# A change to a kernel

A Trainium2 kernel in raw Bass. Each change is traced through the code before it is run; then its result is given, and at the end why.

## The inputs

From the reference program:

~~~python
kernel_name = 'mk_decoder_postln_d1_seqx_r8_7aa371'
~~~

The reference program's inputs, by name, type and shape:

~~~text
x: float32 [2, 256, 256]
ctx_512: float32 [2, 512, 64]
L0_attn_Wq_down: float32 [64, 256]
L0_attn_bq_down: float32 [64]
L0_attn_Wkv_down: float32 [64, 256]
L0_attn_bkv_down: float32 [64]
L0_attn_Wq_up: float32 [128, 64]
L0_attn_bq_up: float32 [128]
L0_attn_Wk_up: float32 [128, 64]
L0_attn_bk_up: float32 [128]
L0_attn_Wv_up: float32 [256, 64]
L0_attn_bv_up: float32 [256]
L0_attn_Wo: float32 [256, 256]
L0_attn_bo: float32 [256]
L0_xattn_Wq: float32 [2048, 256]
L0_xattn_w_kc_q: float32 [16, 128, 192]
L0_xattn_w_kc_kv: float32 [16, 128, 64]
L0_xattn_W_qr: float32 [16, 192, 64]
L0_xattn_W_kr: float32 [16, 64, 64]
L0_xattn_Wo: float32 [256, 2048]
L0_ffn_gate: float32 [8, 256]
L0_ffn_expert_bias: float32 [8]
L0_ffn_w1: float32 [8, 128, 256]
L0_ffn_w2: float32 [8, 256, 128]
L0_ffn_w3: float32 [8, 128, 256]
L0_ffn_shared_w1: float32 [128, 256]
L0_ffn_shared_w2: float32 [256, 128]
L0_ffn_shared_w3: float32 [128, 256]
~~~

## The kernel

This version passes the check below. Parts that the changes do not touch are left out, as marked.

~~~python
from contextlib import ExitStack
import concourse.bass as bass
from concourse import mybir
F32 = mybir.dt.float32
F32R = mybir.dt.float32r
BF16 = mybir.dt.bfloat16
ACT = mybir.ActivationFunctionType
ALU = mybir.AluOpType
AX = mybir.AxisListType
P = 128
D = 256
T = 512
NT = T // P
SEQ = 256
NH = 16
HD = 16
NQUAD = NH // 4
NPAIR = NH // 2
LK = 512
DC = 64
NKC = LK // P
NE = 8
EPS = 1e-5
KROWS = 3 * HD
NUNIT = 2 * NPAIR
NGRP = 2 * NQUAD
ALAG = 2
LAG = 2
NQ = 2 * LAG + 1
def decoder_layer(nc, x, ctx, Wq_down, bq_down, Wkv_down, bkv_down, Wq_up, bq_up, Wk_up, bk_up, Wv_up,
# ... lines 31 to 33 left out
    with stack:
        def sb(name, shape, dt=F32, scope=stack):
            return scope.enter_context(nc.sbuf_tensor(name, shape, dt))
        def sem(name):
            return stack.enter_context(nc.semaphore(name))
        cx = ExitStack()
        rs = sb("rs", [P, T], scope=cx)
        wos_nat = sb("wos_nat", [P, 2, D], scope=cx)
        lat = sb("lat", [P, T], scope=cx)
        rtmp = sb("rtmp", [P, 2, T], scope=cx)
# ... lines 44 to 49 left out
        cx.close()
        probs = sb("probs", [P, 2, NKC, 512])
        ident = sb("ident", [P, P])
        identb = sb("identb", [P, P], BF16)
# ... lines 54 to 59 stand in the diff
        xT = x1T
        M_sb = sb("M_sb", [P, 2, NPAIR, P])
# ... lines 62 to 68 stand in the diff
        rstd = sb("rstd", [P, 3, NT, 2])
        early = ExitStack()
        ca = ExitStack()
        dense = sb("dense", [P, 2, 2, T], scope=ca)
        dhi = sb("dhi", [P, 2, 2, T], F32R, scope=ca)
        dlo = sb("dlo", [P, 2, 2, T], F32R, scope=ca)
        rc = sb("rc", [P, T], scope=ca)
        ca.close()
# ... lines 77 to 86 stand in the diff
        wq = sb("wq", [P, NH, D], scope=early)
        wcq = sb("wcq", [P, NH, 192], scope=early)
        wqr0 = sb("wqr0", [P, NH, DC], scope=early)
# ... lines 90 to 96 stand in the diff
        bo_row = sb("bo_row", [P, D], scope=early)
# ... lines 98 to 111 stand in the diff
        x2 = sb("x2", [P, NT, D], scope=late)
        x2T = sb("x2T", [P, 2, T], scope=late)
        y = sb("y", [P, NT, D], scope=late)
        xe = sb("xe", [P, 2, NE, 2, SEQ], BF16, scope=late)
        xs = sb("xs", [P, 4, 2, D], BF16, scope=late)
        sil = sb("sil", [P, 2, SEQ], scope=late)
        hid = sb("hid", [P, 2, SEQ], BF16, scope=late)
# ... lines 119 to 125 stand in the diff
        psums = sb("psums", [P, 2, 512], scope=late)
        xrcp = sb("xrcp", [P, 2, SEQ], scope=late)
        w1n = sb("w1n", [P, NE, D], BF16, scope=late)
        w3n = sb("w3n", [P, NE, D], BF16, scope=late)
        w2n = sb("w2n", [P, 2, NE, P], BF16, scope=late)
        w13T = sb("w13T", [P, NE, 2, 2, P], BF16, scope=late)
        sw13n = sb("sw13n", [P, 2, D], scope=late)
        sw2n = sb("sw2n", [P, 2, P], scope=late)
        sw13T = sb("sw13T", [P, 2, 2, P], scope=late)
        sw2T = sb("sw2T", [P, D], scope=late)
        gate_n = sb("gate_n", [NE, D], scope=late)
        gateT = sb("gateT", [P, 2, NE], scope=late)
        ebias = sb("ebias", [P, NE], scope=late)
        before = sb("before", [P, NE, NE], scope=late)
        gexp = sb("gexp", [P, NT, NE], scope=late)
        gsc = sb("gsc", [P, 4, NT, NE], scope=late)
        cmp = sb("cmp", [P, 2, NT, NE, NE], scope=late)
        late.close()
        ps = stack.enter_context(nc.psum_tensor("ps", [P, 8, 512], F32))
# ... lines 145 to 148 left out
        ld_bias = sem("ld_bias")
        ld_rope = sem("ld_rope")
        ld_rows = sem("ld_rows")
        ld_kv = sem("ld_kv")
        ld_wkr = sem("ld_wkr")
# ... lines 154 to 160 stand in the diff
        wd_ps = sem("wd_ps")
        wd_sb = sem("wd_sb")
# ... lines 163 to 172 left out
        half_sb = sem("half_sb")
        rot_tmp = sem("rot_tmp")
# ... lines 175 to 177 left out
        v_init = sem("v_init")
        hi_sb = sem("hi_sb")
        lo_sb = sem("lo_sb")
        scratch_w = [sem(f"scratch_w{h}") for h in range(2)]
        stack_ld = [sem(f"stack_ld{h}") for h in range(2)]
# ... lines 183 to 186 left out
        mT_ps = sem("mT_ps")
        mT_sb = sem("mT_sb")
        m_ld = [sem(f"m_ld{i}") for i in range(NGRP)]
# ... lines 190 to 203 left out
        WoT_out = sem("WoT_out")
        U_ps = sem("U_ps")
        U_out = sem("U_out")
        kv_rot = sem("kv_rot")
        kvT_ps = sem("kvT_ps")
        kvT_sb = sem("kvT_sb")
# ... lines 210 to 228 left out
        xm_sb = sem("xm_sb")
# ... lines 230 to 250 left out
        up_done = sem("up_done")
        sil_sb = sem("sil_sb")
# ... lines 253 to 259 stand in the diff
        @block.sync
        def _(sp):
            sp.dma_start(x_nat[:], x_rows).then_inc(ld_x, 16)
            sp.dma_start(wd_nat[0:DC, :], Wkv_down).then_inc(ld_down, 16)
            sp.dma_start(wd_nat[DC:P, :], Wq_down).then_inc(ld_down, 16)
# ... lines 265 to 273 stand in the diff
            sp.dma_start(wkr[DC:P, :, DC:P], kr[1]).then_inc(ld_wkr, 16)
            sp.dma_start(wqr0[:], W_qr[:, 0:P, :].rearrange("h q r -> q h r")).then_inc(ld_wqr, 16)
            qr = W_qr[:, P:192, :].rearrange("(p two) q r -> two q p r", two=2)
            sp.dma_start(wqr1[0:DC, :, :], qr[0]).then_inc(ld_wqr, 16)
            sp.dma_start(wqr1[DC:P, :, :], qr[1]).then_inc(ld_wqr, 16)
            def weights(g):
                hs = slice(4 * g, 4 * g + 4)
                sp.dma_start(wq[:, hs, :], xWq.rearrange("(h k) i -> k h i", k=P)[:, hs, :]).then_inc(ld_wg[g], 16)
                sp.dma_start(wcq[:, hs, :], w_kc_q.rearrange("h k q -> k h q")[:, hs, :]).then_inc(ld_wg[g], 16)
# ... lines 283 to 305 stand in the diff
            for i in range(NGRP):
                b, g = i // NQUAD, i % NQUAD
                sp.wait_ge(mT_sb, i + 1)
                for hh in range(4):
                    h = 4 * g + hh
                    r0 = 64 * (h % 2) + KROWS
                    sp.dma_start(QS[r0:r0 + 2, h // 2, b * SEQ:(b + 1) * SEQ].bitcast(F32),
                                 mT[2 * hh:2 * hh + 2, i % 2, :].bitcast(F32)).then_inc(m_ld[i], 16)
            sp.wait_ge(M_out, NPAIR)
            sp.wait_ge(U_out, NPAIR)
            sp.wait_ge(exp_sb, 4 * NGRP)
# ... lines 317 to 320 left out
            sp.dma_start(ebias[:], expert_bias.rearrange("(a e) -> a e", a=1).broadcast_to([P, NE])).then_inc(ld_sh, 16)
# ... lines 322 to 326 left out
        @block.gpsimd
        def _(pool):
            g = nc.gpsimd
            pool.dma_start(kv_raw[:], ctx.rearrange("b (j p) c -> p (b j) c", p=P)).then_inc(ld_kv, 16)
            pool.dma_start(kvc_sb[:], kv_c).then_inc(ld_kv, 16)
            pool.dma_start(kvs_sb[:], kv_s).then_inc(ld_kv, 16)
            g.memset(ident[:], 0.0).then_inc(consts, 1)
            pool.wait_ge(consts, 1)
# ... lines 335 to 345 stand in the diff
            g.memset(V1[:, :, :, HD:HD + 1], 1.0).then_inc(v_init, 1)
            pool.wait_ge(ld_wos, 16)
            for c in range(2):
                g.tensor_copy(WoP_nat[:, c, :, 0:HD],
                              wos_nat[:, c, :].rearrange("p (h r) -> p h r", r=HD)).then_inc(wop_pad, 1)
            g.memset(sel[:], 0.0).then_inc(consts, 1)
            pool.wait_ge(consts, 6)
            g.affine_select(out=sel[:].rearrange("p (g r) -> p g r", g=4), in_=sel[:].rearrange("p (g r) -> p g r", g=4),
                            pattern=[[-32, 4], [0, 32]], compare_op=ALU.not_equal, fill=1.0,
                            base=-HD, channel_multiplier=1).then_inc(consts, 1)
            g.tensor_copy(identb[:], ident[:]).then_inc(consts, 1)
            pool.wait_ge(ld_kv, 48)
            for b in range(2):
                bs = slice(NKC * b, NKC * b + NKC)
                H = DC // 2
                g.tensor_tensor(kv_tmp[:, bs, 0:H], kv_raw[:, bs, H:DC], kvs_sb[:, :, 0:H], ALU.mult).then_inc(kv_rot, 1)
                g.tensor_tensor(kv_tmp[:, bs, H:DC], kv_raw[:, bs, 0:H], kvs_sb[:, :, H:DC], ALU.mult).then_inc(kv_rot, 1)
                g.tensor_tensor(kv_dup[:, bs, 0, :], kv_raw[:, bs, :], kvc_sb[:], ALU.mult).then_inc(kv_rot, 1)
                pool.wait_ge(kv_rot, 5 * b + 3)
                g.tensor_tensor(kv_dup[:, bs, 0, :], kv_dup[:, bs, 0, :], kv_tmp[:, bs, :], ALU.add).then_inc(kv_rot, 1)
                pool.wait_ge(kv_rot, 5 * b + 4)
                g.tensor_copy(kv_dup[:, bs, 1, :], kv_dup[:, bs, 0, :]).then_inc(kv_rot, 1)
            pool.wait_ge(ld_rows, 32)
            pool.wait_ge(xT_ps, 2)
            for t in range(NT):
                g.tensor_tensor(x_nat[:, t, :], x_nat[:, t, :], bo_row[:], ALU.add).then_inc(xbo, 1)
# ... lines 372 to 379 left out
            pool.wait_ge(exp_sb, 4 * NGRP)
            pool.wait_ge(M_out, NPAIR)
            pool.wait_ge(U_out, NPAIR)
# ... lines 383 to 388 left out
            g.affine_select(out=before[:], in_=before[:], pattern=[[1, NE], [-1, NE]], compare_op=ALU.is_gt, fill=0.0,
                            base=0, channel_multiplier=0).then_inc(const2, 1)
            for n in range(NUNIT + LAG - 1):
                m = n - LAG
                if m >= 0:
                    s = m % 2
                    pool.wait_ge(xexp_sb, NKC * m + 2)
# ... lines 396 to 398 left out
                    for kc in range(2, NKC):
                        pool.wait_ge(xexp_sb, NKC * m + kc + 1)
# ... lines 401 to 406 left out
                if n == NPAIR + LAG + 2:
                    reciprocal_root(1, 0)
                if n == NPAIR + LAG + 3:
                    reciprocal_root(1, 1)
            reciprocal_root(1, 2)
            reciprocal_root(1, 3)
# ... lines 413 to 418 stand in the diff
                return ps[:, k, :]
            pe.wait_ge(consts, 2)
            pe.wait_ge(ld_x, 16)
            for c in range(2):
                for t in range(NT):
                    mm = pe.transpose(ps[:, c, t * P:(t + 1) * P], x_nat[:, t, c * P:(c + 1) * P], ident[:])
                mm.then_inc(xT_ps, 1)
            pe.wait_ge(ld_down, 32)
            for c in range(2):
                mm = pe.transpose(ps[:, 2, c * P:(c + 1) * P], wd_nat[:, c * P:(c + 1) * P], ident[:])
            mm.then_inc(wd_ps, 1)
            pe.wait_ge(ld_up, 48)
            pe.transpose(ps[:, 3, 0:P], wu_nat[:], ident[:])
            for c in range(2):
                mm = pe.transpose(ps[0:DC, 3, P + c * P:2 * P + c * P], wv_nat[:, c, :], ident[:])
# ... lines 434 to 441 left out
            for g in range(4):
                for c in range(2):
                    mm = pe.transpose(ps[:, 4 + g // 2, (g % 2) * D + c * P:(g % 2) * D + (c + 1) * P],
                                      WoP_nat[:, c, 4 * g:4 * g + 4, :].rearrange("p h r -> p (h r)"), ident[:])
# ... lines 446 to 448 left out
            for kq in range(2):
                rows = slice(DC * kq, DC * kq + DC)
                pe.matmul(bank(2 * kq), WuT[rows, :], lat[rows, :], start=True, stop=True).then_inc(up_ps, 1)
                for s in range(2):
                    mm = pe.matmul(ps[DC * s:DC * s + DC, 2 * kq + 1, :], WuT[rows, DC * (1 - s):DC * (1 - s) + DC],
# ... lines 454 to 459 left out
            mm.then_inc(v_ps, 1)
            pe.wait_ge(ld_wkr, 32)
# ... lines 462 to 474 stand in the diff
                n = 4 * i + j
                if n == 0:
# ... lines 477 to 483 stand in the diff
                    h = 4 * g + hp + 2 * k
                    r0 = 64 * (h % 2)
                    mm = pe.matmul(ps[:, n % 2, k * SEQ:(k + 1) * SEQ], QS[r0:r0 + KROWS, h // 2, t * P:(t + 1) * P],
                                   KS[r0:r0 + KROWS, h // 2, b * SEQ:(b + 1) * SEQ], start=True, stop=True)
# ... lines 488 to 494 stand in the diff
                mm.then_inc(mT_ps, 1)
            def attn_exp(i, j):
                b, g = i // NQUAD, i % NQUAD
                h = 4 * g + j
                n = 4 * i + j
                r0 = 64 * (h % 2)
                if j == 0:
                    pe.wait_ge(m_ld[i], 64)
                if n >= 2:
                    pe.wait_ge(exp_sb, n - 1)
                for kc in range(2):
                    mm = pe.matmul(ps[:, 2 + n % 2, kc * SEQ:(kc + 1) * SEQ],
                                   KS[r0:r0 + KROWS + 2, h // 2, b * SEQ + kc * P:b * SEQ + (kc + 1) * P],
                                   QS[r0:r0 + KROWS + 2, h // 2, b * SEQ:(b + 1) * SEQ], start=True, stop=True)
                mm.then_inc(exp_ps, 1)
            def attn_pv(i):
                b, g = i // NQUAD, i % NQUAD
# ... lines 512 to 526 left out
            def attn_proj(t, o, gs):
                pe.wait_ge(cn_sb, NQUAD * (t // 2 + 1))
# ... lines 529 to 532 left out
            def normed_T(k, src, t, bank_no):
                pe.wait_ge(norm_sb[k], t + 1)
                for c in range(2):
                    mm = pe.transpose(ps[:, bank_no, c * P:(c + 1) * P], src[:, t, c * P:(c + 1) * P], ident[:])
# ... lines 537 to 551 left out
                                   start=True, stop=True)
                mm.then_inc(C_ps, 1)
# ... lines 554 to 560 stand in the diff
                                          wo[:, c, (2 * p + k) * P:(2 * p + k + 1) * P], ident[:])
                mm.then_inc(WoT_ps, 1)
            def step_D(p):
# ... lines 564 to 566 left out
                for k in range(2):
                    o = ps[DC * k:DC * k + DC, 6, D:2 * D]
                    pe.matmul(o, wqr0[:, 2 * p + k, :], C_sb[:, k, :], start=True, stop=False)
                    mm = pe.matmul(o, wqr1[DC * k:DC * k + DC, p, :], C_sb[DC * k:DC * k + DC, 2, :], start=False, stop=True)
                mm.then_inc(D_ps, 1)
            def step_U(p):
                pe.wait_ge(WoT_out, p + 1)
                for k in range(2):
                    mm = pe.matmul(ps[DC * k:DC * k + DC, 5, 0:D], wckv[:, 2 * p + k, :], WoT_sb[:, k, :],
                                   start=True, stop=True)
                mm.then_inc(U_ps, 1)
            def step_M(p):
                pe.wait_ge(D_out, p + 1)
                pe.wait_ge(U_out, p + 1)
                for c in range(2):
                    mm = pe.matmul(ps[:, 5, D + c * P:D + (c + 1) * P], D_sb[:, c * P:(c + 1) * P], wkrT[:, p, :],
# ... lines 583 to 588 stand in the diff
                        attn_max(i, j)
                    if i >= ALAG:
                        attn_exp(i - ALAG, j)
                    if i >= ALAG + 1 and j == 0:
                        attn_pv(i - ALAG - 1)
                    if i >= ALAG + 1 and j == 2:
                        attn_sum(i - ALAG - 1)
                    if i == NGRP and j < 2:
                        if j == 0:
                            pe.wait_ge(max_sb, 4 * NGRP)
# ... lines 599 to 608 stand in the diff
                    pe.wait_ge(nT_sb[0], 2)
                    pe.wait_ge(D_out, NPAIR)
                    pe.wait_ge(M_out, NPAIR)
                if n == NPAIR:
                    pe.wait_ge(nT_sb[0], 4)
# ... lines 614 to 620 stand in the diff
            def xmax(n, r):
                b = n // NPAIR
                hh, qt = r // 2, r % 2
                u = 4 * n + r
                s = n % NQ
# ... lines 626 to 630 left out
                q = slice(qt * P, qt * P + P)
                o = bank(u % 2)
                pe.matmul(o, QA[:, s, hh, q], KA[:, b * LK:(b + 1) * LK], start=True, stop=False)
                pe.matmul(o, QB[0:DC, s, hh, q], KB[0:DC, b * LK:(b + 1) * LK],
                          start=False, stop=True).then_inc(xmax_ps, 1)
# ... lines 636 to 652 stand in the diff
                o = bank(2 + u % 2)
                pe.matmul(o, KA[:, k0:k0 + P], QA[:, s, :, :], start=True, stop=False)
                pe.matmul(o, KB[:, k0:k0 + P], QB[:, s, :, :], start=False, stop=True).then_inc(xexp_ps, 1)
            def xsum(n):
                if n == NUNIT - 1:
                    pe.wait_ge(xlast_sb, NKC - 1)
                else:
                    pe.wait_ge(xadd_sb, 3 * n + 3)
                for hh in range(2):
                    mm = pe.matmul(ps[DC * hh:DC * hh + DC, 4 + n % 2, SEQ:2 * SEQ], ones64[:],
                                   psums[:, n % 2, hh * SEQ:(hh + 1) * SEQ], start=True, stop=True)
                mm.then_inc(xsum_done, 1)
            def xpv(n, kc):
                b = n // NPAIR
                pe.wait_ge(xexp_sb, NKC * n + kc + 1)
                if kc == 0 and n >= 2:
                    pe.wait_ge(ctxn_sb, n - 1)
                for hh in range(2):
                    mm = pe.matmul(ps[DC * hh:DC * hh + DC, 4 + n % 2, 0:SEQ], kv_dup[:, NKC * b + kc, 0, :],
                                   probs[:, n % 2, kc, hh * SEQ:(hh + 1) * SEQ], start=(kc == 0), stop=(kc == NKC - 1))
# ... lines 673 to 707 left out
            def out_proj(t, p):
                o = ps[:, 7, 0:SEQ] if t < 2 else ps[:, t - 2, 0:SEQ]
                pe.wait_ge(ctxn_sb, NPAIR * (t // 2) + p + 1)
# ... lines 711 to 714 left out
                if t >= 2 and p == 0:
                    pe.wait_ge(xmax_sb, 4 * NUNIT)
                mm = pe.matmul(o, ctxn[:, p, t * P:(t + 1) * P], U_sb[:, p, :], start=(p == 0), stop=(p == NPAIR - 1))
                if p == NPAIR - 1:
# ... lines 719 to 725 left out
                                       start=(c == 0), stop=(c == 1))
                mm.then_inc(gate_ps, 1)
# ... lines 728 to 734 stand in the diff
                    pe.wait_ge(xe_sb, q - 1)
                pe.wait_ge(xs_sb, q + 1)
# ... lines 737 to 741 left out
            def up(q):
                b, e = q // (NE + 1), q % (NE + 1) - 1
                if q < 2:
                    pe.wait_ge(ctxn_sb, NUNIT - 1 + q)
# ... lines 746 to 757 left out
            def down(q):
                b, e = q // (NE + 1), q % (NE + 1) - 1
                pe.wait_ge(hid_sb, q + 1)
                if q == 0:
                    pe.wait_ge(xexp_sb, NKC * NUNIT)
# ... lines 763 to 773 left out
            for n in range(NUNIT + LAG + 1):
                for r in range(4):
# ... lines 776 to 785 left out
                    if n in (1, 2) and r >= 2:
                        if n == 1 and r == 2:
                            pe.wait_ge(mT_sb, NGRP)
                            pe.wait_ge(WoT_out, NPAIR)
# ... lines 790 to 860 left out
                    down(NE + 1 + e)
            down(2 * NE + 1)
# ... lines 863 to 878 stand in the diff
            a.activation(WuT[:], ps[:, 3, 0:P], ACT.Copy).then_inc(wu_sb, 1)
            a.activation(WvT[:], ps[0:DC, 3, P:3 * P], ACT.Copy).then_inc(wu_sb, 1)
            act.wait_ge(lat_ps, 1)
            act.wait_ge(ld_bias, 8 * 16)
            a.activation(lat[:], ps[:, 6, :], ACT.Identity, bias=bias_d[:, 0:1]).then_inc(lat_sb, 1)
            for kq in range(2):
                act.wait_ge(up_ps, 2 * kq + 1)
                a.activation(dense[:, kq, 0, :], ps[:, 2 * kq, :], ACT.Identity,
                             bias=bias_u[:, 2 * kq:2 * kq + 1]).then_inc(half_sb, 1)
                act.wait_ge(half_sb, kq + 1)
                a.activation(dhi[:, kq, 0, :], dense[:, kq, 0, :], ACT.Copy).then_inc(hi_sb, 1)
            for kq in range(2):
# ... lines 891 to 904 stand in the diff
                if j == 0 and i >= 2:
                    act.wait_ge(pv_done, i - 1)
                a.activation(probs[:, i % 2, j, :], ps[:, 2 + n % 2, :], ACT.Exp, scale=0.25).then_inc(exp_sb, 1)
            def step_C(p):
# ... lines 909 to 911 left out
                a.activation(C_sb[:].rearrange("p a b -> p (a b)"),
                             ps[:, 5:7, :].rearrange("p a b -> p (a b)")[:, 0:3 * D], ACT.Copy).then_inc(C_out, 1)
            def step_WoT(p):
# ... lines 915 to 917 left out
                a.activation(WoT_sb[:].rearrange("p a b -> p (a b)"), ps[:, 7, :], ACT.Copy).then_inc(WoT_out, 1)
            def step_D(p):
# ... lines 920 to 922 left out
                a.activation(D_sb[:], ps[:, 6, D:2 * D], ACT.Copy).then_inc(D_out, 1)
            def step_U(p):
                act.wait_ge(U_ps, p + 1)
                a.activation(U_sb[:, p, :], ps[:, 5, 0:D], ACT.Copy).then_inc(U_out, 1)
            def step_M(p):
                act.wait_ge(M_ps, p + 1)
                a.activation(M_sb[:, :, p, :], ps[:, 5, D:2 * D].rearrange("p (c m) -> p c m", c=2), ACT.Copy).then_inc(M_out, 1)
            steps = [step_C, step_WoT, step_D, step_U, step_M]
            def attn_ct(i):
                b, g = i // NQUAD, i % NQUAD
                act.wait_ge(pv_done, i + 1)
                a.activation(CT[:, g, b * SEQ:(b + 1) * SEQ], ps[:, 4, 0:SEQ], ACT.Copy).then_inc(ct_sb, 1)
            def normed_T(k, dst, t, bank_no):
# ... lines 936 to 941 stand in the diff
                        attn_exp(i - ALAG, j)
                    if i >= ALAG + 1 and j == 0:
# ... lines 944 to 956 stand in the diff
                    for hh in range(2):
                        h = slice(DC * hh, DC * hh + DC)
                        o = h if rows == 0 else slice(DC * (1 - hh), DC * (1 - hh) + DC)
                        a.activation(QA[o, n % NQ, hh, :], ps[h, 6, 0:SEQ], ACT.Copy).then_inc(qhi_sb, 1)
            def xexp(n, kc):
                u = NKC * n + kc
# ... lines 963 to 967 left out
            def expert_weights(m):
# ... lines 969 to 971 left out
                if m % 2 == 0:
                    a.activation(w13T[:, e, :, :, :].rearrange("p a b c -> p (a b c)"), o[:, 0:4 * P], ACT.Copy).then_inc(ew_sb, 1)
                else:
                    a.activation(w2T[:, e, :], o[:, 0:2 * P], ACT.Copy).then_inc(ew_sb, 1)
            def shared_weights(r):
                act.wait_ge(shw_ps, r + 1)
                if r < 2:
                    a.activation(sw13T[:, r].rearrange("p b c -> p (b c)"), ps[:, 7, 0:SEQ], ACT.Copy).then_inc(shw_sb, 1)
                elif r == 2:
                    a.activation(sw2T[:], ps[:, 7, 0:SEQ], ACT.Copy).then_inc(shw_sb, 1)
                else:
                    a.activation(gateT[:].rearrange("p a b -> p (a b)"), ps[:, 7, 0:2 * NE], ACT.Copy).then_inc(shw_sb, 1)
            def gate_exp(b, o):
                act.wait_ge(gate_ps, b + 1)
                a.activation(gexp[:, 2 * b:2 * b + 2].rearrange("p a b -> p (a b)"), o[:, 0:2 * NE], ACT.Exp,
                             scale=-1.0).then_inc(gexp_sb, 1)
            def scaled_T(q):
                act.wait_ge(xeT_ps, q + 1)
                a.activation(xe[:, q // NE, q % NE].rearrange("p c q -> p (c q)"),
                             ps[:, 6 + q % 2, 0:SEQ].bitcast(BF16), ACT.Copy).then_inc(xe_sb, 1)
            def silu(q):
                act.wait_ge(up_done, q + 1)
# ... lines 994 to 999 stand in the diff
                for r in range(4):
                    if LAG <= n < NUNIT + LAG:
                        xexp(n - LAG, r)
                    if r == 1 and n + 2 < NUNIT:
                        query_hi(n + 2)
                    if n == 0 and r == 0:
                        attn_ct(NGRP - 1)
# ... lines 1007 to 1017 left out
                        gate_exp(0, ps[:, 7, 0:SEQ])
                    if n >= NUNIT + 1:
# ... lines 1020 to 1026 stand in the diff
            normed_T(1, x2T, 3, 1)
            silu(4)
            gate_exp(1, ps[:, 0, :])
# ... lines 1030 to 1034 left out
                silu(NE + 2 + e)
                if e + 2 < NE:
                    scaled_T(NE + e + 2)
# ... lines 1038 to 1043 stand in the diff
            v.tensor_copy(WdT[:].rearrange("p a b -> p (a b)"), ps[:, 2, 0:D]).then_inc(wd_sb, 1)
            dve.wait_ge(wop_ps, 1)
            v.tensor_copy(WoPT[:].rearrange("p a b -> p (a b)"), ps[:, 4:6, :].rearrange("p a b -> p (a b)")).then_inc(wop_sb, 1)
            dve.wait_ge(ld_bias, 8 * 16)
            dve.wait_ge(ld_rope, 32)
            for kq in range(2):
                dve.wait_ge(hi_sb, kq + 1)
                v.tensor_tensor(dlo[:, kq, 0, :], dense[:, kq, 0, :], dhi[:, kq, 0, :].bitcast(F32), ALU.subtract).then_inc(lo_sb, 1)
                dve.wait_ge(up_ps, 2 * kq + 2)
                if kq == 1:
                    dve.wait_ge(rot_sb, 1)
                v.scalar_tensor_tensor(out=rtmp[:, 0, :], in0=ps[:, 2 * kq + 1, :], scalar=bias_u[:, 2 * kq + 1:2 * kq + 2],
                                       in1=rs[:], op0=ALU.add, op1=ALU.mult).then_inc(rot_tmp, 1)
                v.tensor_tensor(rtmp[:, 1, :], dense[:, kq, 0, :], rc[:], ALU.mult).then_inc(rot_tmp, 1)
                dve.wait_ge(rot_tmp, 2 * kq + 2)
                v.tensor_tensor(dense[:, kq, 1, :], rtmp[:, 0, :], rtmp[:, 1, :], ALU.add).then_inc(rot_sb, 1)
            dve.wait_ge(v_ps, 1)
            dve.wait_ge(ld_rows, 32)
# ... lines 1062 to 1068 left out
            for kq in range(2):
                dve.wait_ge(hi_sb, 2 + kq + 1)
                v.tensor_tensor(dlo[:, kq, 1, :], dense[:, kq, 1, :], dhi[:, kq, 1, :].bitcast(F32), ALU.subtract).then_inc(lo_sb, 1)
            dve.wait_ge(kvT_sb, 1)
            v.tensor_tensor(KA[DC:P, :], ps[DC:P, 0:2, :].rearrange("p a b -> p (a b)"), KA[DC:P, :].bitcast(F32),
                            ALU.subtract).then_inc(kvT_lo, 1)
            def attn_norm(i):
                b, g = i // NQUAD, i % NQUAD
                dve.wait_ge(sum_ps, i + 1)
                if i >= 1:
                    dve.wait_ge(cn_sb, i)
                v.reciprocal(rcp[:], ps[:, 4, SEQ:2 * SEQ]).then_inc(rcp_sb, 1)
                dve.wait_ge(rcp_sb, i + 1)
                c = slice(b * SEQ, (b + 1) * SEQ)
                v.tensor_tensor(CN[:, g, c], CT[:, g, c], rcp[:], ALU.mult).then_inc(cn_sb, 1)
            def norm_stats(k, t, src, base):
# ... lines 1085 to 1088 left out
                v.tensor_tensor(resid[:, t, :], src, base[:, t, :], ALU.add).then_inc(r_sb[k], 1)
# ... lines 1090 to 1093 left out
            def norm_apply(k, t, dst):
                dve.wait_ge(rstd_sb[k], t + 1)
                v.tensor_scalar(dst[:, t, :], resid[:, t, :], mv[:, k, t, 0:1], rstd[:, k, t, 1:2], ALU.subtract,
                                ALU.mult).then_inc(norm_sb[k], 1)
            for i in range(NGRP + ALAG):
                if i == NGRP + 1:
                    for t in range(2):
                        norm_apply(0, t, x1)
                for j in range(4):
                    if i < NGRP:
# ... lines 1104 to 1106 left out
                        if j == 0 and i >= 2:
                            dve.wait_ge(msplit_sb, i - 1)
# ... lines 1109 to 1116 stand in the diff
                        dve.wait_ge(mT_ps, i - 1)
                    v.tensor_copy(mhi[:, i % 2], mneg[:, i % 2]).then_inc(mhi_sb, 1)
                    dve.wait_ge(mhi_sb, i + 1)
# ... lines 1120 to 1125 stand in the diff
                        norm_stats(0, t, ps[:, t, 0:D], x_nat)
            def query_lo(n):
                for hh in range(2):
                    dve.wait_ge(qhi_sb, 4 * n + 4)
                    h = slice(DC * hh, DC * hh + DC)
                    v.tensor_tensor(QB[0:DC, n % NQ, hh, :], ps[h, 6, 0:SEQ], QA[h, n % NQ, hh, :].bitcast(F32),
                                    ALU.subtract).then_inc(qlo_sb, 1)
            def xmax(n, r):
                u = 4 * n + r
                hh, qt = r // 2, r % 2
                dve.wait_ge(xmax_ps, u + 1)
                v.tensor_reduce(xmneg[:, n % 4, qt, hh:hh + 1], ps[:, u % 2, :], AX.X, ALU.max,
# ... lines 1138 to 1158 left out
            def routing(b):
# ... lines 1160 to 1168 left out
                v.tensor_tensor(gsc[:, 2, ts], gsc[:, 1, ts], ebias[:].unsqueeze(1).broadcast_to([P, 2, NE]), ALU.add).then_inc(route[b], 1)
# ... lines 1170 to 1177 left out
                v.tensor_tensor(cmp[:, 1, ts], cmp[:, 1, ts], before[:].unsqueeze(1).broadcast_to([P, 2, NE, NE]), ALU.mult).then_inc(route[b], 1)
# ... lines 1179 to 1197 left out
            for n in range(NUNIT + LAG + 2):
# ... lines 1199 to 1233 left out
                if n == NUNIT + 1:
                    for kc in range(1, NKC):
                        dve.wait_ge(xexp_sb, NKC * (NUNIT - 1) + kc + 1)
                        if kc == 1:
                            dve.wait_ge(xsum_done, NUNIT - 2)
# ... lines 1239 to 1245 left out
            def hidden(q):
                dve.wait_ge(sil_sb, q + 1)
                b, e = q // (NE + 1), q % (NE + 1) - 1
                dst = hsh[:, b, :] if e < 0 else hid[:, q % 2, :]
                if q >= 2:
                    dve.wait_ge(down_done, q - 1)
                v.tensor_tensor(dst, sil[:, q % 2, :], ps[:, 4 + q % 2, SEQ:2 * SEQ], ALU.mult).then_inc(hid_sb, 1)
# ... lines 1253 to 1283 left out
def rotary_tables():
    import numpy as np
    half = np.arange(0, DC, 2, dtype=np.float32) / np.float32(DC)
# ... lines 1287 to 1311 left out
~~~

## The check

Each version is built for the chip and then run in the instruction-level simulator with its race detector on. The run must end, and the outputs must be finite and agree with the reference within bounds. A version can fail by a data race, a semaphore race, a deadlock, NaN or inf, wrong values, a read of memory that it has not written, or a refusal by the build. The simulator fills memory that was never written with NaN and refuses most reads of bytes that still belong to an earlier tile.

## Change 1, to the kernel above

~~~diff
--- before.py
+++ after.py
@@ -54,6 +54,7 @@
         ones64 = sb("ones64", [P, DC])
         eps_col = sb("eps_col", [P, 1])
         mhalf = sb("mhalf", [P, 1])
+        own_rows = sb("own_rows", [4, 2])
         x_nat = sb("x_nat", [P, NT, D])
         x1 = sb("x1", [P, NT, D])
         x1T = sb("x1T", [P, 2, T])
@@ -62,7 +63,7 @@
         U_sb = sb("U_sb", [P, NPAIR, D])
         kv_dup = sb("kv_dup", [P, 2 * NKC, 2, DC])
         KA = sb("KA", [P, 2 * LK], F32R)
-        KB = sb("KB", [DC + 2, 2 * LK], F32R)
+        KB = sb("KB", [DC + 4, 2 * LK], F32R)
         resid = sb("resid", [P, NT, D])
         stats = sb("stats", [P, NT, 6])
         mv = sb("mv", [P, 3, NT, 2])
@@ -77,10 +78,11 @@
         CT = sb("CT", [P, NQUAD, T], scope=early)
         CN = sb("CN", [P, NQUAD, T], scope=early)
         rcp = sb("rcp", [P, SEQ], scope=early)
-        C_sb = sb("C_sb", [P, 3, D], scope=early)
-        D_sb = sb("D_sb", [P, D], scope=early)
-        WoT_sb = sb("WoT_sb", [P, 2, D], scope=early)
-        wkrT = sb("wkrT", [P, NPAIR, P], scope=early)
+        mneg = sb("mneg", [P, 2, 2, 4], scope=early)
+        mhi = sb("mhi", [P, 2, 2, 4], F32R, scope=early)
+        msplit = sb("msplit", [P, 2, 2, 4, 2], scope=early)
+        mT = sb("mT", [8, 2, SEQ], F32R, scope=early)
+        pad = sb("pad", [P, 4 * 2 * T - 2 * NQUAD * T + 2 * 2 * T + T - 3 * SEQ], scope=early)
         V1 = sb("V1", [P, NT, NH, 32], scope=early)
         WoPT = sb("WoPT", [P, 4, D], scope=early)
         sel = sb("sel", [P, P], scope=early)
@@ -90,7 +92,17 @@
         wqr1 = sb("wqr1", [P, NPAIR, DC], scope=early)
         wo = sb("wo", [P, 2, NH * P], scope=early)
         wckv = sb("wckv", [P, NH, DC], scope=early)
+        C_sb = sb("C_sb", [P, 3, D], scope=early)
+        D_sb = sb("D_sb", [P, D], scope=early)
+        WoT_sb = sb("WoT_sb", [P, 2, D], scope=early)
+        wkrT = sb("wkrT", [P, NPAIR, P], scope=early)
         WoP_nat = sb("WoP_nat", [P, 2, NH, 32], scope=early)
+        kv_scope = ExitStack()
+        kv_raw = sb("kv_raw", [P, 2 * NKC, DC], scope=kv_scope)
+        kvc_sb = sb("kvc_sb", [P, NKC, DC], scope=kv_scope)
+        kvs_sb = sb("kvs_sb", [P, NKC, DC], scope=kv_scope)
+        kv_tmp = sb("kv_tmp", [P, 2 * NKC, DC], scope=kv_scope)
+        kv_scope.close()
         QS = sb("QS", [P, NPAIR, T], F32R, scope=early)
         KS = sb("KS", [P, NPAIR, T], F32R, scope=early)
         wkr = sb("wkr", [P, NPAIR, P], scope=early)
@@ -98,14 +110,6 @@
         bv_row = sb("bv_row", [P, D], scope=early)
         bias_d = sb("bias_d", [P, 1], scope=early)
         bias_u = sb("bias_u", [P, 4], scope=early)
-        mneg = sb("mneg", [P, 2, 2, 4], scope=early)
-        mhi = sb("mhi", [P, 2, 2, 4], F32R, scope=early)
-        msplit = sb("msplit", [P, 2, 2, 4, 2], scope=early)
-        mT = sb("mT", [8, 2, SEQ], F32R, scope=early)
-        kv_raw = sb("kv_raw", [P, 2 * NKC, DC], scope=early)
-        kvc_sb = sb("kvc_sb", [P, NKC, DC], scope=early)
-        kvs_sb = sb("kvs_sb", [P, NKC, DC], scope=early)
-        kv_tmp = sb("kv_tmp", [P, 2 * NKC, DC], scope=early)
         early.close()
         late = ExitStack()
         ctxn = sb("ctxn", [P, NPAIR, T], scope=late)
@@ -119,7 +123,7 @@
         hsh = sb("hsh", [P, 2, SEQ], scope=late)
         w2T = sb("w2T", [P, NE, D], BF16, scope=late)
         QA = sb("QA", [P, NQ, 2, SEQ], F32R, scope=late)
-        QB = sb("QB", [DC + 2, NQ, 2, SEQ], F32R, scope=late)
+        QB = sb("QB", [DC + 4, NQ, 2, SEQ], F32R, scope=late)
         xmneg = sb("xmneg", [P, 4, 2, 2], scope=late)
         xmhi = sb("xmhi", [P, 4, 2, 2], F32R, scope=late)
         xmsplit = sb("xmsplit", [P, 4, 2, 2, 2], scope=late)
@@ -154,7 +158,9 @@
         ld_wg = [sem(f"ld_wg{g}") for g in range(4)]
         ld_wqr = sem("ld_wqr")
         consts = sem("consts")
+        mask_set = sem("mask_set")
         zeros_ready = sem("zeros_ready")
+        ones_ready = sem("ones_ready")
         xT_ps = sem("xT_ps")
         xT_act = sem("xT_act")
         xT_dve = sem("xT_dve")
@@ -253,7 +259,7 @@
         hid_sb = sem("hid_sb")
         down_done = sem("down_done")
         stored = sem("stored")
-        scratch = nc.dram_tensor("head_scratch", [2, 2, 2, P, T], F32, kind="Internal").ap()
+        scratch = nc.dram_tensor("head_scratch", [2, 2, NPAIR, KROWS, T], F32, kind="Internal").ap()
         block = stack.enter_context(nc.Block())
         x_rows = x.rearrange("b (u p) d -> p (b u) d", p=P)
         wo_view = xWo.rearrange("(c p) n -> p c n", p=P)
@@ -265,9 +271,19 @@
             sp.dma_start(wu_nat[:, 0:DC], Wk_up).then_inc(ld_up, 16)
             sp.dma_start(wu_nat[:, DC:P], Wq_up).then_inc(ld_up, 16)
             sp.dma_start(wv_nat[:], Wv_up.rearrange("(c p) l -> p c l", p=P)).then_inc(ld_up, 16)
+            bd = bkv_down.rearrange("(p a) -> p a", a=1)
+            sp.dma_start(bias_d[0:DC, :], bd).then_inc(ld_bias, 16)
+            sp.dma_start(bias_d[DC:P, :], bq_down.rearrange("(p a) -> p a", a=1)).then_inc(ld_bias, 16)
+            for k, bias in enumerate([bk_up, bq_up]):
+                v = bias.rearrange("(p a) -> p a", a=1)
+                sp.dma_start(bias_u[:, 2 * k:2 * k + 1], v).then_inc(ld_bias, 16)
+                sp.dma_start(bias_u[0:DC, 2 * k + 1:2 * k + 2], v[DC:P]).then_inc(ld_bias, 16)
+                sp.dma_start(bias_u[DC:P, 2 * k + 1:2 * k + 2], v[0:DC]).then_inc(ld_bias, 16)
             sp.dma_start(rc[:], rope_c).then_inc(ld_rope, 16)
             sp.dma_start(rs[:], rope_s).then_inc(ld_rope, 16)
             sp.dma_start(wos_nat[:], Wo.rearrange("(c p) n -> p c n", p=P)).then_inc(ld_wos, 16)
+            sp.dma_start(bo_row[:], bo.rearrange("(a n) -> a n", a=1).broadcast_to([P, D])).then_inc(ld_rows, 16)
+            sp.dma_start(bv_row[:], bv_up.rearrange("(a n) -> a n", a=1).broadcast_to([P, D])).then_inc(ld_rows, 16)
             sp.wait_ge(zeros_ready, 1)
             kr = W_kr.rearrange("(p two) d r -> two d p r", two=2)
             sp.dma_start(wkr[0:DC, :, 0:DC], kr[0]).then_inc(ld_wkr, 16)
@@ -283,23 +299,27 @@
                 sp.dma_start(wckv[:, hs, :], w_kc_kv.rearrange("h k d -> k h d")[:, hs, :]).then_inc(ld_wg[g], 16)
                 sp.dma_start(wo[:, :, 512 * g:512 * g + 512], wo_view[:, :, 512 * g:512 * g + 512]).then_inc(ld_wg[g], 16)
             weights(0)
-            for half in range(2):
+            def heads_out(q, half):
                 for kq in range(2):
-                    sp.wait_ge(hi_sb, 2 * half + kq + 1)
-                    sp.dma_start(scratch[half, kq, 0], dhi[:, kq, half, :].bitcast(F32)).then_inc(scratch_w[half], 16)
-                    sp.wait_ge(lo_sb, 2 * half + kq + 1)
-                    sp.dma_start(scratch[half, kq, 1], dlo[:, kq, half, :].bitcast(F32)).then_inc(scratch_w[half], 16)
-                sp.wait_ge(scratch_w[half], 64)
+                    block = [scratch[half, kq, :, HD * w:HD * w + HD, :] for w in range(3)]
+                    for w in ((0, 1), (0, 2))[kq]:
+                        q.wait_ge(hi_sb, 2 * half + kq + 1)
+                        q.dma_start(block[w], dhi[:, kq, half, :].bitcast(F32)).then_inc(scratch_w[half], 16)
+                    q.wait_ge(lo_sb, 2 * half + kq + 1)
+                    q.dma_start(block[2 - kq], dlo[:, kq, half, :].bitcast(F32)).then_inc(scratch_w[half], 16)
+            def heads_in(q, half):
+                q.wait_ge(scratch_w[half], 96)
                 if half == 0:
-                    sp.wait_ge(zeros_ready, 2)
+                    q.wait_ge(ones_ready, 1)
+                    q.wait_ge(kv_rot, 10)
                 for par in range(2):
-                    for row, (kp, qp) in enumerate([(0, 0), (0, 1), (1, 0)]):
-                        r0 = 64 * par + HD * row
-                        dst = slice(4 * half, 4 * half + 4)
-                        kh = scratch[half, 0, kp].rearrange("(p two r) t -> two r p t", two=2, r=HD)
-                        qh = scratch[half, 1, qp].rearrange("(p two r) t -> two r p t", two=2, r=HD)
-                        sp.dma_start(KS[r0:r0 + HD, dst, :].bitcast(F32), kh[par]).then_inc(stack_ld[half], 16)
-                        sp.dma_start(QS[r0:r0 + HD, dst, :].bitcast(F32), qh[par]).then_inc(stack_ld[half], 16)
+                    for kq, dst in enumerate([KS, QS]):
+                        src = scratch[half, kq].rearrange("(p two) r t -> two r p t", two=2)[par]
+                        q.dma_start(dst[64 * par:64 * par + KROWS, 4 * half:4 * half + 4, :].bitcast(F32), src).then_inc(stack_ld[half], 16)
+            heads_out(sp, 0)
+            heads_out(sp, 1)
+            heads_in(sp, 0)
+            heads_in(sp, 1)
             weights(1)
             weights(2)
             weights(3)
@@ -335,11 +355,16 @@
             g.affine_select(out=ident[:], in_=ident[:], pattern=[[-1, P]], compare_op=ALU.not_equal, fill=1.0,
                             base=0, channel_multiplier=1).then_inc(consts, 1)
             g.memset(wkr[:], 0.0).then_inc(zeros_ready, 1)
-            g.memset(KS[:].bitcast(F32), 1.0).then_inc(zeros_ready, 1)
-            g.memset(KB[:].bitcast(F32), 1.0).then_inc(zeros_ready, 1)
             g.memset(ones64[:], 1.0).then_inc(consts, 1)
             g.memset(eps_col[:], EPS).then_inc(consts, 1)
             g.memset(mhalf[:], -0.5).then_inc(consts, 1)
+            g.memset(own_rows[:], 1.0).then_inc(mask_set, 1)
+            pool.wait_ge(mask_set, 1)
+            g.affine_select(out=own_rows[:], in_=own_rows[:], pattern=[[-2, 2]], compare_op=ALU.is_ge, fill=0.0,
+                            base=0, channel_multiplier=1).then_inc(mask_set, 1)
+            pool.wait_ge(mask_set, 2)
+            g.affine_select(out=own_rows[:], in_=own_rows[:], pattern=[[2, 2]], compare_op=ALU.is_ge, fill=0.0,
+                            base=1, channel_multiplier=-1).then_inc(mask_set, 1)
             g.memset(V1[:], 0.0).then_inc(v_init, 1)
             g.memset(WoP_nat[:], 0.0).then_inc(v_init, 1)
             pool.wait_ge(v_init, 2)
@@ -413,6 +438,7 @@
             for t in range(NT):
                 reciprocal_root(2, t)
         STEPS = 5
+        PRE = 8
         @block.tensor
         def _(pe):
             def bank(k):
@@ -462,13 +488,6 @@
             for p in range(NPAIR):
                 mm = pe.transpose(ps[:, 6 + p // 4, (p % 4) * P:(p % 4 + 1) * P], wkr[:, p, :], ident[:])
             mm.then_inc(wkr_ps, 1)
-            pe.wait_ge(kv_rot, 10)
-            pe.wait_ge(half_sb, 1)
-            pe.wait_ge(rot_tmp, 2)
-            for j in range(2 * NKC):
-                mm = pe.transpose(ps[:, j // NKC, (j % NKC) * P:(j % NKC + 1) * P],
-                                  kv_dup[:, j, :, :].rearrange("p s d -> p (s d)"), ident[:])
-            mm.then_inc(kvT_ps, 1)
             def attn_max(i, j):
                 b, g = i // NQUAD, i % NQUAD
                 t, hp = 2 * b + j // 2, j % 2
@@ -477,7 +496,7 @@
                     pe.wait_ge(kvT_sb, 2)
                     pe.wait_ge(kvT_lo, 1)
                 if j == 0 and i < NQUAD and g % 2 == 0:
-                    pe.wait_ge(stack_ld[g // 2], 12 * 16)
+                    pe.wait_ge(stack_ld[g // 2], 4 * 16)
                 if n >= 2:
                     pe.wait_ge(max_sb, n - 1)
                 for k in range(2):
@@ -488,7 +507,7 @@
                 mm.then_inc(max_ps, 1)
             def attn_maxT(i):
                 pe.wait_ge(msplit_sb, i + 1)
-                pe.wait_ge(WoT_out, sum(1 for k in range(4 * i + 4) if k % STEPS == 1))
+                pe.wait_ge(WoT_out, sum(1 for k in range(min(PRE + 4 * i + 6, STEPS * NPAIR)) if k % STEPS == 1))
                 for u in range(2):
                     mm = pe.transpose(ps[0:8, 7, u * P:(u + 1) * P],
                                       msplit[:, i % 2, u, :, :].rearrange("p h s -> p (h s)"), ident[:])
@@ -554,7 +573,8 @@
             def step_WoT(p):
                 if p >= 1:
                     pe.wait_ge(WoT_out, p)
-                pe.wait_ge(mT_sb, min(NGRP, (STEPS * p + 1) // 4))
+                if STEPS * p + 1 - PRE >= 6:
+                    pe.wait_ge(mT_sb, min(NGRP, (STEPS * p - 1 - PRE) // 4))
                 for k in range(2):
                     for c in range(2):
                         mm = pe.transpose(ps[:, 7, k * D + c * P:k * D + (c + 1) * P],
@@ -583,6 +603,15 @@
                                    start=True, stop=True)
                 mm.then_inc(M_ps, 1)
             steps = [step_C, step_WoT, step_D, step_U, step_M]
+            for k in range(PRE):
+                steps[k % STEPS](k // STEPS)
+            pe.wait_ge(kv_rot, 10)
+            pe.wait_ge(half_sb, 1)
+            pe.wait_ge(rot_tmp, 2)
+            for j in range(2 * NKC):
+                mm = pe.transpose(ps[:, j // NKC, (j % NKC) * P:(j % NKC + 1) * P],
+                                  kv_dup[:, j, :, :].rearrange("p s d -> p (s d)"), ident[:])
+            mm.then_inc(kvT_ps, 1)
             for i in range(NGRP + ALAG):
                 for j in range(4):
                     if i < NGRP:
@@ -599,10 +628,11 @@
                         attn_proj(j, ps[:, j, 0:D], range(NQUAD))
                     if i == NGRP + 1 and 1 <= j < 3:
                         normed_T(0, x1, j - 1, j - 1)
-                    k = 4 * i + j
-                    steps[k % STEPS](k // STEPS)
-                if i < NGRP:
-                    attn_maxT(i)
+                    k = PRE + 4 * i + j
+                    if k < STEPS * NPAIR:
+                        steps[k % STEPS](k // STEPS)
+                    if 1 <= i <= NGRP and j == 1:
+                        attn_maxT(i - 1)
             def query(n):
                 b, p = n // NPAIR, n % NPAIR
                 if n == 0:
@@ -614,7 +644,7 @@
                 if n >= 1:
                     pe.wait_ge(qlo_sb, 2 * n)
                 if n >= 3:
-                    pe.wait_ge(xm_sb, n - 2)
+                    pe.wait_ge(xm_sb, 2 * (n - 2))
                 for c in range(2):
                     mm = pe.matmul(ps[:, 6, 0:SEQ], M_sb[:, c, p, :], x1T[:, c, b * SEQ:(b + 1) * SEQ], start=(c == 0), stop=(c == 1))
                 mm.then_inc(q_ps, 1)
@@ -636,17 +666,16 @@
             def xmaxT(n):
                 pe.wait_ge(xmsplit_sb, n + 1)
                 pe.wait_ge(qlo_sb, 2 * min(NUNIT, n + 3))
-                for hh in range(2):
-                    for qt in range(2):
-                        c0 = hh * SEQ + qt * P
-                        mm = pe.transpose(ps[0:2, 6, c0:c0 + P], xmsplit[:, n % 4, qt, hh, :], ident[:])
+                for qt in range(2):
+                    mm = pe.transpose(ps[0:4, 6, qt * P:(qt + 1) * P],
+                                      xmsplit[:, n % 4, qt, :, :].rearrange("p h s -> p (h s)"), ident[:])
                 mm.then_inc(xmT_ps, 1)
             def xexp(n, kc):
                 b = n // NPAIR
                 u = NKC * n + kc
                 s = n % NQ
                 if kc == 0:
-                    pe.wait_ge(xm_sb, n + 1)
+                    pe.wait_ge(xm_sb, 2 * n + 2)
                 if u >= 2:
                     pe.wait_ge(xexp_sb, u - 1)
                 k0 = b * LK + kc * P
@@ -728,7 +757,7 @@
             def scaled_T(b, e):
                 q = NE * b + e
                 if q == 0:
-                    pe.wait_ge(xm_sb, NUNIT)
+                    pe.wait_ge(xm_sb, 2 * NUNIT)
                 if q == 1:
                     pe.wait_ge(gexp_sb, 1)
                 if q >= 2:
@@ -863,16 +892,6 @@
         @block.scalar
         def _(act):
             a = nc.scalar
-            bd = bkv_down.rearrange("(p a) -> p a", a=1)
-            act.dma_start(bias_d[0:DC, :], bd).then_inc(ld_bias, 16)
-            act.dma_start(bias_d[DC:P, :], bq_down.rearrange("(p a) -> p a", a=1)).then_inc(ld_bias, 16)
-            for k, bias in enumerate([bk_up, bq_up]):
-                v = bias.rearrange("(p a) -> p a", a=1)
-                act.dma_start(bias_u[:, 2 * k:2 * k + 1], v).then_inc(ld_bias, 16)
-                act.dma_start(bias_u[0:DC, 2 * k + 1:2 * k + 2], v[DC:P]).then_inc(ld_bias, 16)
-                act.dma_start(bias_u[DC:P, 2 * k + 1:2 * k + 2], v[0:DC]).then_inc(ld_bias, 16)
-            act.dma_start(bo_row[:], bo.rearrange("(a n) -> a n", a=1).broadcast_to([P, D])).then_inc(ld_rows, 16)
-            act.dma_start(bv_row[:], bv_up.rearrange("(a n) -> a n", a=1).broadcast_to([P, D])).then_inc(ld_rows, 16)
             act.wait_ge(xT_ps, 1)
             a.activation(xT[:, 0, :], ps[:, 0, :], ACT.Copy).then_inc(xT_act, 1)
             act.wait_ge(wu_ps, 1)
@@ -891,14 +910,8 @@
                 act.wait_ge(rot_sb, kq + 1)
                 a.activation(dhi[:, kq, 1, :], dense[:, kq, 1, :], ACT.Copy).then_inc(hi_sb, 1)
             act.wait_ge(wkr_ps, 1)
-            act.wait_ge(scratch_w[1], 64)
             a.activation(wkrT[:].rearrange("p a b -> p (a b)"), ps[:, 6:8, :].rearrange("p a b -> p (a b)"),
                          ACT.Copy).then_inc(wkr_sb, 1)
-            act.wait_ge(kvT_ps, 1)
-            a.activation(KA[:], ps[:, 0:2, :].rearrange("p a b -> p (a b)"), ACT.Copy).then_inc(kvT_sb, 1)
-            act.wait_ge(zeros_ready, 3)
-            act.wait_ge(kvT_sb, 1)
-            a.activation(KB[0:DC, :], KA[0:DC, :].bitcast(F32), ACT.Copy).then_inc(kvT_sb, 1)
             def attn_exp(i, j):
                 n = 4 * i + j
                 act.wait_ge(exp_ps, n + 1)
@@ -936,6 +949,13 @@
                 act.wait_ge(nT_ps[k], t + 1)
                 a.activation(dst[:, :, t * P:(t + 1) * P], ps[:, bank_no, 0:D].rearrange("p (c q) -> p c q", c=2),
                              ACT.Copy).then_inc(nT_sb[k], 1)
+            for k in range(PRE):
+                steps[k % STEPS](k // STEPS)
+            act.wait_ge(kvT_ps, 1)
+            a.activation(KA[:], ps[:, 0:2, :].rearrange("p a b -> p (a b)"), ACT.Copy).then_inc(kvT_sb, 1)
+            act.wait_ge(ones_ready, 2)
+            act.wait_ge(kvT_sb, 1)
+            a.activation(KB[0:DC, :], KA[0:DC, :].bitcast(F32), ACT.Copy).then_inc(kvT_sb, 1)
             for i in range(NGRP + ALAG):
                 for j in range(4):
                     if i >= ALAG:
@@ -944,13 +964,14 @@
                         attn_ct(i - ALAG - 1)
                     if i == NGRP + 1 and 1 <= j < 3:
                         normed_T(0, x1T, j - 1, j - 1)
-                    k = 4 * i + j
-                    steps[k % STEPS](k // STEPS)
-                if i < NGRP:
-                    act.wait_ge(mT_ps, i + 1)
-                    if i >= 2:
-                        act.wait_ge(m_ld[i - 2], 64)
-                    a.activation(mT[:, i % 2, :], ps[0:8, 7, 0:SEQ], ACT.Copy).then_inc(mT_sb, 1)
+                    k = PRE + 4 * i + j
+                    if k < STEPS * NPAIR:
+                        steps[k % STEPS](k // STEPS)
+                    if 1 <= i <= NGRP and j == 1:
+                        act.wait_ge(mT_ps, i)
+                        if i >= 3:
+                            act.wait_ge(m_ld[i - 3], 64)
+                        a.activation(mT[:, (i - 1) % 2, :], ps[0:8, 7, 0:SEQ], ACT.Copy).then_inc(mT_sb, 1)
             def query_hi(n):
                 act.wait_ge(q_ps, n + 1)
                 for rows in range(2):
@@ -994,6 +1015,7 @@
                 if q >= 2:
                     act.wait_ge(hid_sb, q - 1)
                 a.activation(sil[:, q % 2, :], ps[:, 4 + q % 2, 0:SEQ], ACT.Silu).then_inc(sil_sb, 1)
+            act.wait_ge(mask_set, 3)
             query_hi(0)
             query_hi(1)
             for n in range(NUNIT + LAG + 1):
@@ -1020,7 +1042,9 @@
                         scaled_T(4 * (n - NUNIT - 1) + r)
                 if n < NUNIT:
                     act.wait_ge(xmT_ps, n + 1)
-                    a.activation(QB[DC:DC + 2, n % NQ, :, :].rearrange("p a b -> p (a b)"), ps[0:2, 6, :], ACT.Copy).then_inc(xm_sb, 1)
+                    for hh in range(2):
+                        a.activation(QB[DC:DC + 4, n % NQ, hh, :], ps[0:4, 6, 0:SEQ], ACT.Copy,
+                                     scale=own_rows[0:4, hh:hh + 1]).then_inc(xm_sb, 1)
             for q in range(4):
                 silu(q)
             normed_T(1, x2T, 2, 0)
@@ -1038,6 +1062,8 @@
         @block.vector
         def _(dve):
             v = nc.vector
+            v.memset(KS[:].bitcast(F32), 1.0).then_inc(ones_ready, 1)
+            v.memset(KB[:].bitcast(F32), 1.0).then_inc(ones_ready, 1)
             dve.wait_ge(xT_ps, 2)
             v.tensor_copy(xT[:, 1, :], ps[:, 1, :]).then_inc(xT_dve, 1)
             dve.wait_ge(wd_ps, 1)
@@ -1109,8 +1135,6 @@
                         v.tensor_reduce(mneg[:, i % 2, u, hp:4:2],
                                         ps[:, n % 2, :].rearrange("p (h k) -> p h k", h=2), AX.X, ALU.max,
                                         negate=True).then_inc(max_sb, 1)
-                    if i >= ALAG + 1 and j == 2:
-                        attn_norm(i - ALAG - 1)
                 if i < NGRP:
                     dve.wait_ge(max_sb, 4 * i + 4)
                     if i >= 2:
@@ -1120,6 +1144,8 @@
                     v.tensor_copy(msplit[:, i % 2, :, :, 0], mhi[:, i % 2].bitcast(F32))
                     v.tensor_tensor(msplit[:, i % 2, :, :, 1], mneg[:, i % 2], mhi[:, i % 2].bitcast(F32),
                                     ALU.subtract).then_inc(msplit_sb, 1)
+                if i >= ALAG + 1:
+                    attn_norm(i - ALAG - 1)
                 if i == NGRP:
                     dve.wait_ge(xbo, NT)
                     for t in range(2):
~~~

### Trace

1. Hunks in order.
 - `own_rows` [4,2] is new; `KB` and `QB` go from `DC + 2` to `DC + 4` partitions.
 - Early scope: `mneg`, `mhi`, `msplit`, `mT` move behind `rcp`, a `pad` follows; `C_sb`, `D_sb`, `WoT_sb`, `wkrT` move behind `wckv`; the kv scratch tiles share bytes with `QS`.
 - Semaphores `mask_set`, `ones_ready` are new; `scratch` becomes [2,2,8,48,512].
 - SP: bias and row loads move from ACT; `heads_out`/`heads_in` replace the scratch loop.
 - Pool: the `KS`/`KB` memsets leave for DVE; `own_rows` is built.
 - PE/ACT: `PRE = 8` steps run before the kvT transposes; `attn_maxT` comes a group later; `stack_ld` and bank 7 waits change; the `scratch_w[1]` wait on ACT goes.
 - Cross phase: `xmaxT` gives 4 rows, `xm_sb` counts 2 per unit.
 - DVE: memsets first; `attn_norm` moves to the end of its group.

2. Head scratch. For K, `hi` goes to w 0 and 1 and `lo` to `block[2]`; for Q, `hi` goes to 0 and 2 and `lo` to `block[1]`. The three products hi·hi, hi·lo, lo·hi match the old `[(0, 0), (0, 1), (1, 0)]`. Six DMAs per half give 96, the value in `q.wait_ge(scratch_w[half], 96)`. The read is `(p two) r t -> two r p t`, [48,4,512], into `dst[64 * par:64 * par + KROWS, 4 * half:4 * half + 4, :]`. Four DMAs give 64, as in `4 * 16`. The write pairs [8,16,512] with [128,512]: both 65536 elements in the same (head, row, token) order. Whether the builder accepts unequal ranks is not shown. The local name `block` shadows only inside `heads_out`.

3. Early bytes, offsets from the common start. The ca scope has `dense` 0–8192, `dhi` –16384, `dlo` –24576, `rc` –26624. New: `CT` –8192, `CN` –16384, `rcp` –17408, `mneg` –17472, `mhi` –17536, `msplit` –17664, `mT` –19712. `pad` is 4096−4096+2048+512−768 = 1792 words, 7168 bytes, ending at 26880. So `V1`, memset early by Pool, starts past `rc`.

4. Does something small overwrite `dlo` before its DMA has read it? `mneg`, `mhi`, `msplit` lie at `dlo` bytes 1024–1280, within kq 0, half 0. DVE writes them after `max_ps`, PE having waited `stack_ld[0]`, issued after `scratch_w[0]` reached 96. That orders them.
 `mT` lies at `dlo` bytes 1280–3328 and crosses 2048 into half 1, read under `scratch_w[1]`. The old ACT wait is gone. The first `mT` write is at i=1, j=1. Before it PE runs k = 8+2 = 10, step_C(2), which needs heads 4 and 5 from `weights(1)`. SP issues `weights(1)` after `heads_in(sp, 1)`, behind `scratch_w[1]` ≥ 96. `attn_maxT(0)` also needs `WoT_out` ≥ 3, and WoT(2) reads the same group's `wo`. The `ld_wg` wait itself is in lines left out and unchanged; with it, the write is ordered. `CT`, `CN`, `rcp` come at i=3, after `stack_ld[1]` was waited at i=2.

5. The kv tiles take 2048+1024+1024+2048 = 6144 bytes, all within `QS` (16384), none in `KS`. So the early DVE memset of `KS` hits no kv bytes, and `QS` is written only after `q.wait_ge(kv_rot, 10)`. `KS` loads wait `ones_ready` 1; the Trainium skill states VectorE's queue is strict FIFO, so the `KS` memset is the one that supplies it. `KB`'s ACT copy waits 2. `QS` rows 48–49 come from `m_ld` before `attn_exp`.

6. Late aliases. `wcq` is now 56064–68352, `wo` 74496–90880, `C_sb` to `wkrT` 94976–105216, `QS` 109312–125696. `QA` (58368–68608) and `QB` (to 78848) lie on `wcq`, `wqr0`, `wqr1`, `wo`; query(0) waits `D_out`, `M_out` 8 first. `w2n` and `w13T` fall on the moved step tiles, and Pool waits `M_out`, `U_out` 8. The last late tile ends near 115936, in `QS`, behind `exp_sb` 32 for the loads.

7. Space. The persistent part: 16384+512+256+256+16+12288+8192+8192+4096·4+288 = 62768. Early ends at 142080+4096+2048+20 = 148244. Total 211012, against about 208 KiB by the Trainium skill's SBUF page. About 1.8 KiB remain, enough for small alignment padding.

8. Bank 7. `attn_maxT(m)` follows step 4m+13, and its wait counts WoT steps in range(4m+14): exact. WoT(p), step 5p+1, must wait for (5p−9)//4 evacuations; the code has `(STEPS * p - 1 - PRE) // 4`. p=3 gives 1 and p=7 gives 6, right. The last step k=39 falls at i=7, j=3; `attn_maxT(7)` at i=8.

9. Does the new order lock up? ACT drains `mT` at the same (i, 1); DVE's tail i waits `mT_ps` i−1, a transpose PE issued in loop i−1. `mT` slot (i−1)%2 waits `m_ld[i - 3]`, its previous user. `attn_norm(i-3)` waits `sum_ps` from loop i, and the msplit work goes ahead of it. attn_proj needs `cn_sb` 4, met at i=6. The PRE steps need only pairs 0 and 1, in `weights(0)`, issued before the head traffic. No cycle.

10. Banks under the PRE steps. C(0) writes banks 5 and 6, WoT(0) bank 7. Earlier PE sat behind `kvT_sb` 2 and `kvT_lo` 1 first, which also covered the `wkrT` copy (banks 6, 7) and the V evacuation on DVE. Now C(0) depends on its own waits. `wkr_sb` exists and ACT increments it, but step_C's opening lines and V's banks are left out. This stays a possible collision, not a shown one. The kvT transposes keep `half_sb` 1 and `rot_tmp` 2 for banks 0 and 1.

11. Cross maxima. `own_rows` keeps p−2hh ≥ 0 and 1−p+2hh ≥ 0, so rows 2hh and 2hh+1; `mask_set` 1, 2, 3 order the Pool ops, and ACT waits 3. The transpose rows are (hh, s); `QB` rows 64–67 get them masked, and `KB` rows 64–67 are ones. The sum equals the old two rows. A per-partition scale pointer is allowed on ACTIVATE by the Trainium skill's ScalarE page.
 `xm_sb` is 2 per unit: the waits 2(n−2), 2n+2 and 2·NUNIT are scaled. For bank 6, `xmaxT(n)` waits `qlo_sb` of query n+2, which waited 2n. At n = 14 that is short, but PE's r=3 `xexp` wait meets an ACT instruction queued after both copies of the previous unit.

12. Remaining counts: `ld_bias` has 2+6 DMAs = 128 and `ld_rows` 32, as awaited. `consts` keeps its order, the mask using its own semaphore.

13. No printed line shows a fault. The riskiest new access is the `mT` write over `dlo` half 1, closed by the `weights(1)` load that step_C(2) consumes, issued behind `q.wait_ge(scratch_w[half], 96)`. The leftover doubts are a bank 5 or 6 collision at C(0), then the unequal DMA ranks. The forecast is a pass.

Verdict before the run: it passes the check (chance of passing: 69 in 100).

### Result

The version passed the check.

## Why change 1 passed

A near version failed with a data race:

~~~text
RaceCondition: Single-core race (core 0)
WRITE(rc) without proper synchronization with prior op WRITE(V1) which is Pool instruction #18, but this WRITE is only synchronized with Pool instructions through #4. The current op is SDMA packets on HWDGE queue of SP (qSPDynamicHW) engines 0,1,2,3,4,5,6,7,8,9,10,11,12,13,14,15 (#14 on engine 0).
Prior Instruction I-204 :  PL Memset out=[dt.float32@V1_set:[[2048, 128], [1, 2048]]] mode=Const constant=0  update:S[v_init]++1
[cut]
~~~

From that version to this one:

~~~diff
--- before.py
+++ after.py
@@ -79,4 +79,9 @@
         CN = sb("CN", [P, NQUAD, T], scope=early)
         rcp = sb("rcp", [P, SEQ], scope=early)
+        mneg = sb("mneg", [P, 2, 2, 4], scope=early)
+        mhi = sb("mhi", [P, 2, 2, 4], F32R, scope=early)
+        msplit = sb("msplit", [P, 2, 2, 4, 2], scope=early)
+        mT = sb("mT", [8, 2, SEQ], F32R, scope=early)
+        pad = sb("pad", [P, 4 * 2 * T - 2 * NQUAD * T + 2 * 2 * T + T - 3 * SEQ], scope=early)
         V1 = sb("V1", [P, NT, NH, 32], scope=early)
         WoPT = sb("WoPT", [P, 4, D], scope=early)
@@ -93,4 +98,10 @@
         wkrT = sb("wkrT", [P, NPAIR, P], scope=early)
         WoP_nat = sb("WoP_nat", [P, 2, NH, 32], scope=early)
+        kv_scope = ExitStack()
+        kv_raw = sb("kv_raw", [P, 2 * NKC, DC], scope=kv_scope)
+        kvc_sb = sb("kvc_sb", [P, NKC, DC], scope=kv_scope)
+        kvs_sb = sb("kvs_sb", [P, NKC, DC], scope=kv_scope)
+        kv_tmp = sb("kv_tmp", [P, 2 * NKC, DC], scope=kv_scope)
+        kv_scope.close()
         QS = sb("QS", [P, NPAIR, T], F32R, scope=early)
         KS = sb("KS", [P, NPAIR, T], F32R, scope=early)
@@ -100,12 +111,4 @@
         bias_d = sb("bias_d", [P, 1], scope=early)
         bias_u = sb("bias_u", [P, 4], scope=early)
-        mneg = sb("mneg", [P, 2, 2, 4], scope=early)
-        mhi = sb("mhi", [P, 2, 2, 4], F32R, scope=early)
-        msplit = sb("msplit", [P, 2, 2, 4, 2], scope=early)
-        mT = sb("mT", [8, 2, SEQ], F32R, scope=early)
-        kv_raw = sb("kv_raw", [P, 2 * NKC, DC], scope=early)
-        kvc_sb = sb("kvc_sb", [P, NKC, DC], scope=early)
-        kvs_sb = sb("kvs_sb", [P, NKC, DC], scope=early)
-        kv_tmp = sb("kv_tmp", [P, 2 * NKC, DC], scope=early)
         early.close()
         late = ExitStack()
@@ -309,4 +312,5 @@
                 if half == 0:
                     q.wait_ge(ones_ready, 1)
+                    q.wait_ge(kv_rot, 10)
                 for par in range(2):
                     for kq, dst in enumerate([KS, QS]):
~~~

The place most likely to break was the start of `V1`. The change moves `C_sb`, `D_sb`, `WoT_sb` and `wkrT` away from the tiles ahead of `V1`. In the kernel before the change, their 10240 bytes put `V1` at 17408 + 10240 = 27648, past the end of `rc` at 26624 (the early and `ca` scopes share a start).

In the near version nothing replaces them: `V1` follows `rcp` at 17408 and runs to 25600, over the first 1024 bytes of `rc` (24576 to 26624). Pool's `g.memset(V1[:], 0.0)` and SP's `sp.dma_start(rc[:], rope_c)` then write the same bytes with no order. The message names exactly that pair: `WRITE(rc)` against the Pool Memset I-204 on `V1`.

Here `mneg`, `mhi`, `msplit` and `mT` add 2304 bytes and `pad = sb("pad", ...)` adds 7168, so `V1` starts at 26880, 256 bytes past `rc`. Neither part suffices alone. The rule, that overlapping writes need an order, is the message's; the offsets come from the code.

The trace in hindsight. The forecast was right. Step 3 decided it: `V1` "starts past `rc`", recounted as 26880 against 26624. Step 13 ranks the `mT` write over `dlo` as riskiest, while the near run broke at the place step 3 had closed; the `mT` ordering also recounts, with 10 as step_C(2) and three WoT steps below 14. Steps 4, 10 and 11 lean partly on left-out lines: the `ld_wg` wait, the opening of step_C, and where `xmaxT` is called. The passing check settles the collision at C(0) left open in step 10 (for the simulator), the unequal DMA ranks in step 2 and that the tiles of step 7 fit. Behaviour on a chip was not run.

To carry over. When a change moves tiles out of a scope whose bytes an earlier closed scope also used, recompute the offset of each tile behind them. Check every early write there against loads into the old tiles that nothing orders with it.
